# A change to a kernel

A Trainium2 kernel in Tile for eight cores. Each change is traced through the code before it is run; then its result is given, and at the end why.

## The inputs

From the reference program:

~~~python
kernel_name = 'mk_audio_tower_d1_tok_audfeat256_r4_b3420e'
~~~

The reference program's inputs, by name, type and shape, before any split over the cores:

~~~text
x: bfloat16 [64, 256, 128]
L0_tok_filt: bfloat16 [8, 128]
L0_tok_W_k: bfloat16 [1024, 64]
L0_tok_b_k: bfloat16 [64]
L0_attn_x_mix: bfloat16 [6, 64]
L0_attn_W_r: bfloat16 [64, 64]
L0_attn_W_k: bfloat16 [64, 64]
L0_attn_W_v: bfloat16 [64, 64]
L0_attn_W_o: bfloat16 [64, 64]
L0_attn_A_w: bfloat16 [64, 64]
L0_attn_B_w: bfloat16 [64, 64]
L0_attn_b_w: bfloat16 [64]
L0_attn_A_a: bfloat16 [64, 64]
L0_attn_B_a: bfloat16 [64, 64]
L0_attn_b_a: bfloat16 [64]
L0_attn_A_g: bfloat16 [64, 128]
L0_attn_B_g: bfloat16 [128, 64]
L0_attn_k_k: bfloat16 [64]
L0_attn_k_a: bfloat16 [64]
L0_attn_r_k: bfloat16 [64]
L0_attn_gn_w: bfloat16 [64]
L0_attn_gn_b: bfloat16 [64]
L0_ffn_gamma: bfloat16 [64]
L0_ffn_beta: bfloat16 [64]
L0_ffn_Wr: bfloat16 [64, 8]
L0_ffn_br: bfloat16 [8]
L0_ffn_W1: bfloat16 [8, 64, 128]
L0_ffn_b1: bfloat16 [8, 128]
L0_ffn_W2: bfloat16 [8, 128, 64]
L0_ffn_b2: bfloat16 [8, 64]
~~~

## The kernel

This version passes the check below.

~~~python
import numpy as np
import ml_dtypes
import concourse.bass as bass
from concourse import mybir
F32 = mybir.dt.float32
F16 = mybir.dt.float16
BF16 = mybir.dt.bfloat16
I32 = mybir.dt.int32
U16 = mybir.dt.uint16
ACT = mybir.ActivationFunctionType
OP = mybir.AluOpType
DECAY_SCALE = -0.6065306597126334
KSH = 56.0 * float(np.log(2.0))
NLEV = 7
def _bc(ap, dim, n):
    shape = list(ap.shape)
    shape[dim] = n
    return ap.broadcast_to(shape)
def input_shard_spec():
    return {"x": (("core_a", "core_b", "hbm"), None, None)}
def _consts():
    i = np.arange(128)
    ident = np.eye(128)
    half = (i[:, None] // 64) == (i[None, :] // 64)
    cblk = np.eye(128) - half / 64.0
    tri = (i[:, None] <= i[None, :]) * 1.0
    avg2 = np.zeros((128, 2))
    avg2[:64, 0] = 1 / 64.0
    avg2[64:, 1] = 1 / 64.0
    ones = np.full((128, 128), 1 / 128.0)
    blk = half * 1.0
    c64 = np.eye(64) - 1 / 64.0
    cdup = np.tile(c64, (2, 2))
    idup = np.tile(np.eye(64), (2, 2))
    d8 = (i[:, None] // 8 == np.arange(8)[None, :]) * 1.0
    pack = np.concatenate([ident, cblk, tri, ones, blk, cdup, idup, avg2, d8], axis=1).astype(np.float16)
    strict = (i[:, None] < i[None, :]) * 1
    incl = (i[:, None] <= i[None, :]) * 1
    maskA = np.concatenate([strict, incl, strict, incl], axis=1).astype(np.uint16)
    lev = []
    for n in range(NLEV):
        s = 1 << n
        j = np.array([c for c in range(128) if (c // s) % 2 == 0])
        m = ((i[:, None] // (2 * s)) == (j[None, :] // (2 * s))) & ((i[:, None] // s) % 2 == 1)
        lev.append(m.astype(np.uint16))
    masks = np.concatenate([maskA] + lev, axis=1)
    return pack, masks
def kernel(tc, ins, outs):
    nc = tc.nc
    out = outs[0]
    pack, masks = _consts()
    c_pack = nc.inline_tensor(pack, name="cpack")
    c_id = nc.inline_tensor(np.eye(128).astype(ml_dtypes.bfloat16), name="cid")
    c_mask = nc.inline_tensor(masks, name="cmask")
    A = lambda n: ins["L0_attn_" + n]
    Fn = lambda n: ins["L0_ffn_" + n]
    x = ins["x"]
    SHARE = {"he0": ("big", 2), "he1": ("big", 2)}
    for a, b in (("og", "t1"), ("sqo", "sqk"), ("sqh", "sqk"), ("h2s", "asb"), ("yg", "tw"), ("repa", "rep"),
                 ("repo", "rep"), ("reph", "rep"), ("gt6", "gt"), ("gt7", "gt"), ("svb", "gt"), ("sq", "sqk"), ("repk", "sgt")):
        SHARE[a] = (b, 1)
    for j in range(8):
        SHARE[f"zs{j // 4}{j % 4}"] = ("zs", 3)
    with tc.sbuf_pool(name="const", bufs=1) as cp, tc.sbuf_pool(name="work", bufs=1) as work, tc.psum_pool(
        name="ps0", bufs=3
    ) as pp0, tc.psum_pool(name="ps1", bufs=3) as pp1, tc.psum_pool(name="ps2", bufs=2) as pp2:
        pools = [pp0, pp1, pp2]
        def psq(q, shape, dt=F32):
            return pools[q].tile(shape, dt, name=f"ps{q}", tag=f"ps{q}")
        def ctile(shape, dt, name):
            return cp.tile(shape, dt, name=name)
        xtok = [ctile([128, 2, 4, 128], BF16, f"xtok{q}") for q in range(2)]
        def xload(q, eng):
            for hh in range(2):
                eng.dma_start(
                    out=xtok[q][:, hh], in_=x[4 * hh + 2 * q : 4 * hh + 2 * q + 2, :, :].flatten().rearrange("(p f) -> p f", p=128)
                )
        identb = ctile([128, 128], BF16, "identb")
        wk = ctile([128, 8, 64], BF16, "wk")
        filt = ctile([8, 128], BF16, "filt")
        cpk = ctile([128, pack.shape[1]], F16, "cpk")
        NBIG = 7
        ident, cblk, tri, ones128, blkc, cdup, idup = (cpk[:, 128 * k : 128 * k + 128] for k in range(NBIG))
        avg2f = cpk[:, 128 * NBIG : 128 * NBIG + 2]
        d8 = cpk[0:64, 128 * NBIG + 2 : 128 * NBIG + 10]
        wall = ctile([64, 8, 64], BF16, "wall")
        aat = ctile([64, 64], BF16, "aat")
        ba = ctile([64, 64], BF16, "ba")
        bsrc = ctile([64, 5, 64], BF16, "bsrc")
        mk = ctile([128, 512 + 64 * NLEV], U16, "mk")
        xload(0, nc.sync)
        nc.scalar.dma_start(out=identb[:], in_=c_id[:, :])
        nc.scalar.dma_start(out=filt[:], in_=ins["L0_tok_filt"][:, :])
        nc.scalar.dma_start(out=wk[:], in_=ins["L0_tok_W_k"][:, :].rearrange("(f d) k -> d f k", f=8))
        xload(1, nc.sync)
        nc.scalar.dma_start(out=cpk[:], in_=c_pack[:, :])
        nc.sync.dma_start(out=wall[:, 2], in_=A("W_k")[:, :])
        nc.sync.dma_start(out=wall[:, 1], in_=A("A_w")[:, :])
        nc.sync.dma_start(out=wall[:, 3], in_=A("W_v")[:, :])
        nc.sync.dma_start(out=aat[:], in_=A("A_a")[:, :])
        nc.sync.dma_start(out=ba[:], in_=A("B_a")[:, :])
        nc.sync.dma_start(out=wall[:, 0], in_=A("W_r")[:, :])
        nc.sync.dma_start(out=wall[:, 6:8], in_=A("A_g")[:, :].rearrange("k (g m) -> k g m", g=2))
        nc.sync.dma_start(out=bsrc[:, 0], in_=A("B_w")[:, :])
        nc.sync.dma_start(out=bsrc[:, 1:3], in_=A("B_g")[:, :].rearrange("(g k) m -> k g m", g=2))
        nc.sync.dma_start(out=bsrc[:, 3], in_=A("W_o")[:, :])
        nc.sync.dma_start(out=mk[:], in_=c_mask[:, :])
        NA = 9
        vrowa = ctile([NA, 128], BF16, "vrowa")
        vb = lambda ap: _bc(ap.unsqueeze(1), 1, 2)
        mix = A("x_mix")
        nc.gpsimd.dma_start(out=vrowa[0:4, :], in_=vb(mix[0:4, :]))
        nc.gpsimd.dma_start(out=vrowa[4:6, :], in_=vb(mix[3:5, :]))
        nc.gpsimd.dma_start(out=vrowa[6:8, :], in_=vb(_bc(mix[5:6, :], 0, 2)))
        nc.gpsimd.dma_start(out=vrowa[8:9, :], in_=vb(ins["L0_tok_b_k"][:].unsqueeze(0)))
        VN = [A("b_a"), A("k_k"), A("k_a"), A("r_k"), A("gn_w"), A("gn_b"), Fn("gamma"), Fn("beta")]
        NV = len(VN)
        vrow = ctile([NV, 128], BF16, "vrow")
        for k, v in enumerate(VN):
            nc.gpsimd.dma_start(out=vrow[k : k + 1, :], in_=vb(v[:].unsqueeze(0)))
        V_BA, V_KK, V_KA, V_RK, V_GW, V_GB, V_GAM, V_BET = range(NV)
        bwrow = ctile([128, 128], BF16, "bwrow")
        nc.gpsimd.dma_start(out=bwrow[:], in_=_bc(_bc(A("b_w")[:].unsqueeze(0).unsqueeze(1), 0, 128), 1, 2))
        w1 = ctile([128, 8, 128], BF16, "w1")
        w2 = ctile([128, 8, 64], BF16, "w2")
        b1r = ctile([8, 128], BF16, "b1r")
        w1bd = ctile([128, 2, 8, 128], F16, "w1bd")
        wr = ctile([128, 8], BF16, "wr")
        brb = ctile([128, 8], BF16, "brb")
        b2r = ctile([64, 64], BF16, "b2r")
        xT = [ctile([128, 2, 520], BF16, f"xT{q}") for q in range(2)]
        Asb = [work.tile([128, 4, 8, 128], F16, name=f"Asb{q}", tag=f"big_{q}", bufs=2) for q in range(2)]
        Esb = [[[ctile([128, 4, 128], F16, f"Esb{q}{hh}_{n}") for n in range(NLEV)] for hh in range(2)] for q in range(2)]
        XX = [[ctile([128, 1152], F16, f"XX{q}{hh}") for hh in range(2)] for q in range(2)]
        S0 = [ctile([128, 2, 128], BF16, f"S0{q}") for q in range(2)]
        E2 = [ctile([128, 4, 130], BF16, f"E2{q}") for q in range(2)]
        hs = [ctile([128, 2, 258], F16, f"hs{q}") for q in range(2)]
        hcp = [ctile([128, 512], F16, f"hcp{q}") for q in range(2)]
        xnb = [ctile([128, 512], F16, f"xn{q}") for q in range(2)]
        ygs_ = [ctile([128, 512], F16, f"ygs{q}") for q in range(2)]
        c2 = lambda t: t[:, 0:496].rearrange("p (a b) -> p a b", a=2)
        ysb = [[ctile([128, 4, 64], BF16, f"ysb{q}{hh}") for hh in range(2)] for q in range(2)]
        wbd = ctile([128, 2, 8, 128], F16, "wbd")
        bd = ctile([128, 5, 128], F16, "bd")
        kc = ctile([128, 2], F32, "kc")
        nc.vector.memset(xT[0][:, :, 512:520], 0.0)
        nc.vector.memset(xT[1][:, :, 512:520], 0.0)
        nc.vector.memset(kc[:, 0:1], KSH)
        nc.vector.memset(kc[:, 1:2], -KSH)
        for q in range(2):
            nc.vector.memset(hs[q][:, :, 0:1], 0.0)
        nc.vector.memset(wbd[:], 0.0)
        nc.vector.memset(bd[:], 0.0)
        id8 = work.tile([128, 1024], F16, name="id8", tag="ar_1", bufs=1)
        v8 = lambda t: t.rearrange("p (k i) -> p k i", i=128)
        def fill(q, hh):
            if hh == 0 and q == 0:
                nc.vector.tensor_copy(v8(id8[:]), _bc(identb[:].unsqueeze(1), 1, 8))
            nc.vector.tensor_copy(XX[q][hh][:, 0:1024], id8[:])
            for n in range(NLEV):
                nc.vector.tensor_copy(Esb[q][hh][n][:], v8(id8[:, 0:512]))
        filtT = ctile([128, 8], BF16, "filtT")
        wc = ctile([128, 8, 64], F16, "wc")
        def xtrans(q):
            for hh in range(2):
                tp = psq(q, [128, 4, 128], BF16)
                for j in range(4):
                    nc.tensor.transpose(tp[:, j], xtok[q][:, hh, j], identb[:])
                dst = xT[q][:, hh, 0:512].rearrange("d (p j) -> d j p", j=4)
                if hh == 0:
                    nc.vector.tensor_copy(dst, tp[:])
                else:
                    nc.scalar.copy(dst, tp[:])
        fps = psq(1, [128, 8], BF16)
        nc.tensor.transpose(fps[:], filt[:], identb[0:8, 0:8])
        nc.vector.tensor_copy(filtT[:], fps[:])
        nc.vector.tensor_tensor(out=wc[:], in0=wk[:], in1=_bc(filtT[:].unsqueeze(2), 2, 64), op=OP.mult)
        xtrans(0)
        avg2 = ctile([128, 2], BF16, "avg2")
        vec8 = ctile([128, NA], F32, "vec8")
        h_ = [work.tile([128, 512], F16, name=f"h_{q}", tag=f"h_{q}", bufs=1) for q in range(2)]
        def conv(q):
            hp = psq(q, [128, 512])
            for hh in range(2):
                for f in range(8):
                    nc.tensor.matmul(
                        hp[64 * hh : 64 * hh + 64], lhsT=wc[:, f], rhs=xT[q][:, hh, f : f + 512],
                        start=(f == 0), stop=(f == 7),
                    )
            nc.scalar.activation(h_[q][:], hp[:], ACT.Relu, bias=vec8[:, 8:9])
            nc.gpsimd.tensor_copy(c2(hcp[q]), h_[q][:].rearrange("p (a b) -> p a b", a=2)[:, :, 0:248])
        vps8 = psq(1, [128, NA], BF16)
        nc.tensor.transpose(vps8[:], vrowa[:], identb[0:NA, 0:NA])
        nc.vector.tensor_copy(vec8[:], vps8[:])
        conv(0)
        aps = psq(2, [64, 64], BF16)
        nc.tensor.transpose(aps[:], aat[:], identb[0:64, 0:64])
        aaT = ctile([64, 64], BF16, "aaT")
        nc.scalar.copy(aaT[:], aps[:])
        abps = psq(2, [64, 64])
        nc.tensor.matmul(abps[:], lhsT=aaT[:], rhs=ba[:], start=True, stop=True)
        vcab = ctile([64, 2, 64], F16, "vcab")
        nc.scalar.copy(vcab[:, 1], abps[:])
        nc.vector.tensor_copy(avg2[:], avg2f)
        rm = ctile([64, 2], F32, "rm")
        nc.vector.reduce_sum(rm[:, 0:1], wall[:, 3], axis=mybir.AxisListType.X)
        nc.vector.tensor_scalar(rm[:, 0:1], rm[:, 0:1], -1.0 / 64, None, OP.mult)
        nc.vector.tensor_scalar(vcab[:, 0], wall[:, 3], rm[:, 0:1], None, OP.add)
        wm = ctile([64, 2, 8, 64], F16, "wm")
        for lo, hi, src in ((0, 4, wall[:, 0:4]), (4, 6, vcab[:]), (6, 8, wall[:, 6:8])):
            nc.vector.tensor_tensor(
                out=wm[:, 1, lo:hi], in0=src, in1=_bc(vec8[0:64, lo:hi].unsqueeze(2), 2, 64), op=OP.mult
            )
            nc.vector.tensor_sub(wm[:, 0, lo:hi], src, wm[:, 1, lo:hi])
        vec = ctile([128, NV], F32, "vec")
        nkk = ctile([128, 4], F32, "nkk")
        col = lambda k: vec[:, k : k + 1]
        bsf = ctile([64, 5, 64], F16, "bsf")
        rkbd = ctile([128, 128], F16, "rkbd")
        ident32 = ctile([128, 128], F32, "ident32")
        def prep1():
            for d in range(2):
                wps = psq(2, [128, 8, 64])
                nc.tensor.matmul(
                    wps[:].rearrange("p a b -> p (a b)"), lhsT=cdup[0:64], rhs=wm[:, d].rearrange("p a b -> p (a b)"),
                    start=True, stop=True,
                )
                nc.vector.tensor_copy(wbd[0:64, d, :, 0:64], wps[0:64])
                nc.scalar.copy(wbd[64:128, d, :, 64:128], wps[64:128])
        def prep2():
            vps = psq(2, [128, NV], BF16)
            nc.tensor.transpose(vps[:], vrow[:], identb[0:NV, 0:NV])
            nc.vector.tensor_copy(vec[:], vps[:])
            nc.vector.tensor_scalar(nkk[:, 0:1], col(V_KK), -1.0, None, OP.mult)
            nc.vector.tensor_scalar(nkk[:, 1:2], col(V_KA), -0.5, 1.0, OP.mult, OP.add)
            nc.vector.tensor_scalar(nkk[:, 2:3], col(V_KA), 0.5, None, OP.mult)
            nc.vector.tensor_scalar(nkk[:, 3:4], col(V_BA), 0.5, None, OP.mult)
            nc.vector.reduce_sum(rm[:, 1:2], bsrc[:, 3], axis=mybir.AxisListType.X)
            nc.vector.tensor_scalar(rm[:, 1:2], rm[:, 1:2], -1.0 / 64, None, OP.mult)
            nc.vector.tensor_copy(bsf[:, 0:4], bsrc[:, 0:4])
            nc.vector.tensor_scalar(bsf[:, 4], bsrc[:, 3], rm[:, 1:2], None, OP.add)
            bps_ = psq(2, [128, 5, 64])
            nc.tensor.matmul(
                bps_[:].rearrange("p a b -> p (a b)"), lhsT=idup[0:64], rhs=bsf[:].rearrange("p a b -> p (a b)"),
                start=True, stop=True,
            )
            nc.vector.tensor_copy(bd[0:64, :, 0:64], bps_[0:64])
            nc.scalar.copy(bd[64:128, :, 64:128], bps_[64:128])
            nc.vector.tensor_copy(ident32[:], ident)
            nc.gpsimd.tensor_scalar(rkbd[:], blkc, col(V_RK), 0.0, OP.mult, OP.add)
        for q in range(2):
            nc.gpsimd.memset(Asb[q][:], 0.0)
            nc.gpsimd.memset(S0[q][:], 0.0)
            nc.gpsimd.memset(E2[q][:, :, 0:1], 2.0**56)
        for hh in range(2):
            sl = slice(64 * hh, 64 * hh + 64)
            nc.gpsimd.dma_start(out=w1[sl], in_=Fn("W1")[:, :, :].rearrange("e d h -> d e h"))
            nc.gpsimd.dma_start(out=wr[sl], in_=Fn("Wr")[:, :])
            nc.gpsimd.memset(w1bd[64 - 64 * hh : 128 - 64 * hh, hh], 0.0)
        nc.gpsimd.dma_start(out=w2[:], in_=Fn("W2")[:, :, :].rearrange("e h d -> h e d"))
        nc.gpsimd.dma_start(out=b1r[:], in_=Fn("b1")[:, :])
        nc.gpsimd.dma_start(out=brb[:], in_=_bc(Fn("br")[:].unsqueeze(0), 0, 128))
        nc.gpsimd.dma_start(out=b2r[:], in_=_bc(Fn("b2")[:, :].unsqueeze(0), 0, 8))
        for q in range(2):
            for t in (hcp[q], xnb[q], ygs_[q]):
                nc.gpsimd.memset(t[:, 496:512], 0.0)
        ffn = []
        def ffn_prep():
            for hh in range(2):
                sl = slice(64 * hh, 64 * hh + 64)
                nc.gpsimd.tensor_scalar(w1bd[sl, hh], w1[sl], vec[sl, V_GAM : V_GAM + 1], 0.0, OP.mult, OP.add)
            betb = ctile([128, 1], BF16, "betb")
            nc.vector.tensor_copy(betb[:], col(V_BET))
            bps = psq(2, [128, 8])
            for e in range(8):
                nc.tensor.matmul(bps[:, e : e + 1], lhsT=w1[0:64, e], rhs=betb[0:64], start=True, stop=True)
            b1ps = psq(2, [128, 8], BF16)
            nc.tensor.transpose(b1ps[:], b1r[:], identb[0:8, 0:8])
            b1s = ctile([128, 8], F32, "b1s")
            nc.vector.tensor_copy(b1s[:], b1ps[:])
            b1c = ctile([128, 8], F32, "b1c")
            nc.vector.tensor_tensor(out=b1c[:], in0=bps[:], in1=b1s[:], op=OP.add)
            betf = ctile([64, 128], BF16, "betf")
            nc.vector.tensor_copy(betf[:], _bc(betb[0:64], 1, 128))
            rps = psq(2, [128, 8])
            nc.tensor.matmul(rps[:], lhsT=betf[:], rhs=wr[0:64], start=True, stop=True)
            brc = ctile([128, 8], F32, "brc")
            nc.vector.tensor_tensor(out=brc[:], in0=rps[:], in1=brb[:], op=OP.add)
            wrbd = ctile([128, 2, 8], F16, "wrbd")
            nc.gpsimd.memset(wrbd[:], 0.0)
            for hh in range(2):
                sl = slice(64 * hh, 64 * hh + 64)
                nc.gpsimd.tensor_scalar(wrbd[sl, hh], wr[sl], vec[sl, V_GAM : V_GAM + 1], 0.0, OP.mult, OP.add)
            b2p = ctile([64, 8, 64], F16, "b2p")
            nc.gpsimd.tensor_tensor(
                out=b2p[:], in0=_bc(b2r[:].unsqueeze(1), 1, 8), in1=_bc(d8.unsqueeze(2), 2, 64), op=OP.mult
            )
            ffn.append((b1c, brc, wrbd, b2p))
        def stream(q):
            def ps(shape, dt=F32):
                return psq(q, shape, dt)
            def wt(shape, dt, name):
                tag, n = SHARE.get(name, (name, 1))
                return work.tile(shape, dt, name=f"{name}_{q}", tag=f"{tag}_{q}", bufs=n)
            def rsqrt_bc(sq, scale, eps, op, nm, wide=False):
                st = ps([128, 4, 2])
                for c in range(4):
                    nc.tensor.matmul(st[:, c], lhsT=sq[:, 128 * c : 128 * c + 128], rhs=avg2[:], start=True, stop=True)
                xx = wt([128, 8], F32, "nx" + nm)
                yy = wt([128, 8], F32, "ny" + nm)
                tt = wt([128, 8], F32, "nt" + nm)
                uu = wt([128, 8], F32, "nu" + nm)
                nc.vector.tensor_scalar(xx[:], st[:].rearrange("p a b -> p (a b)"), scale, eps, OP.mult, op)
                nc.vector.tensor_scalar(yy[:].bitcast(I32), xx[:].bitcast(I32), -0.5, 1597463007.0, OP.mult, OP.add)
                nc.vector.tensor_mul(tt[:], yy[:], yy[:])
                nc.vector.tensor_mul(tt[:], tt[:], xx[:])
                nc.vector.tensor_scalar(uu[:], tt[:], 0.375, -1.25, OP.mult, OP.add)
                nc.vector.tensor_mul(uu[:], uu[:], tt[:])
                rep = wt([128, 4, 2, 64], F32 if wide else F16, "rep" + nm)
                bb = lambda t: _bc(t[:].unsqueeze(2), 2, 64)
                nc.vector.scalar_tensor_tensor(
                    rep[:].rearrange("p a b c -> p (a b) c"), bb(uu), 1.875, bb(yy), OP.add, OP.mult
                )
                bc = ps([128, 512])
                for c in range(4):
                    nc.tensor.matmul(
                        bc[:, 128 * c : 128 * c + 128], lhsT=rep[:, c].rearrange("p a b -> p (a b)"),
                        rhs=ident32[:] if wide else ident, start=True, stop=True,
                    )
                return bc
            if q == 1:
                xtrans(1)
                conv(1)
            h = h_[q]
            hc = ps([128, 512])
            nc.tensor.matmul(hc[:], lhsT=cblk, rhs=h[:], start=True, stop=True)
            sq = wt([128, 512], BF16, "sq")
            nc.scalar.activation(sq[:], hc[:], ACT.Square)
            yield
            bc = rsqrt_bc(sq, 1.0, 1e-5, OP.add, "a")
            nc.vector.tensor_tensor(
                out=hs[q][:, :, 1:257], in0=h[:].rearrange("p (a b) -> p a b", a=2),
                in1=bc[:].rearrange("p (a b) -> p a b", a=2), op=OP.mult,
            )
            yield
            def proj(k, pq=q):
                pr = psq(pq, [128, 2, 256])
                nc.tensor.matmul(pr[:], lhsT=wbd[:, 0, k], rhs=hs[q][:, :, 1:257], start=True, stop=False)
                nc.tensor.matmul(pr[:], lhsT=wbd[:, 1, k], rhs=hs[q][:, :, 0:256], start=False, stop=True)
                return pr[:].rearrange("p a b -> p (a b)")
            pw = proj(1)
            tw = wt([128, 512], F16, "tw")
            nc.scalar.activation(tw[:], pw, ACT.Tanh)
            pk = proj(2)
            ksb = wt([128, 512], F16, "ksb")
            nc.scalar.copy(ksb[:], pk)
            sqk = wt([128, 512], BF16, "sqk")
            nc.scalar.activation(sqk[:], pk, ACT.Square, scale=col(V_KK))
            p2 = ps([128, 4, 128])
            for c in range(4):
                nc.tensor.matmul(p2[:, c], lhsT=tw[:, 128 * c : 128 * c + 128], rhs=bd[:, 0], start=True, stop=False)
                nc.tensor.matmul(p2[:, c], lhsT=ones128, rhs=bwrow[:], start=False, stop=True)
            sgt = wt([128, 4, 128], F32, "sgt")
            nc.scalar.activation(sgt[:], p2[:], ACT.Tanh, scale=0.5)
            sg = wt([128, 4, 128], F16, "sg")
            nc.vector.tensor_scalar(sg[:], sgt[:], 0.5, 0.5, OP.mult, OP.add)
            cum = ps([128, 4, 128])
            for c in range(4):
                nc.tensor.matmul(cum[:, c], lhsT=sg[:, c], rhs=tri, start=True, stop=True)
            E3 = wt([128, 512], BF16, "E3")
            nc.scalar.activation(E2[q][:, :, 1:129], cum[:], ACT.Exp, bias=kc[:, 0:1], scale=DECAY_SCALE)
            nc.scalar.activation(
                E3[:], cum[:].rearrange("p a b -> p (a b)"), ACT.Exp, bias=kc[:, 1:2], scale=-DECAY_SCALE
            )
            yield
            pa = proj(5)
            ath = wt([128, 512], F16, "ath")
            nc.scalar.activation(ath[:], pa, ACT.Tanh, bias=nkk[:, 3:4], scale=0.5)
            bck = rsqrt_bc(sqk, 64.0, 1e-24, OP.max, "k", wide=True)
            kkn = wt([128, 512], F16, "kkn")
            nc.vector.scalar_tensor_tensor(kkn[:], ksb[:], nkk[:, 0:1], bck[:], OP.mult, OP.mult)
            asb = wt([128, 512], F16, "asb")
            nc.vector.tensor_scalar(asb[:], ath[:], -0.5, -0.5, OP.mult, OP.add)
            t1 = wt([128, 512], F16, "t1")
            nc.vector.tensor_scalar(t1[:], ath[:], nkk[:, 2:3], nkk[:, 1:2], OP.mult, OP.add)
            aab = wt([128, 512], F16, "aab")
            nc.vector.tensor_mul(aab[:], kkn[:], asb[:])
            kf = wt([128, 512], F16, "kf")
            nc.vector.tensor_mul(kf[:], ksb[:], t1[:])
            bt = wt([128, 512], BF16, "bt")
            kt = wt([128, 512], BF16, "kt")
            ar = wt([128, 4, 2, 128], BF16, "ar")
            v4 = lambda t: t.rearrange("p (a b) -> p a b", a=4)
            nc.vector.tensor_mul(bt[:], aab[:], E3[:])
            nc.vector.tensor_mul(ar[:, :, 0], v4(kkn[:]), E2[q][:, :, 0:128])
            nc.vector.tensor_mul(kt[:], kf[:], E3[:])
            pr = proj(0)
            nc.vector.tensor_mul(ar[:, :, 1], v4(pr), E2[q][:, :, 1:129])
            def pairs(m, hh, pq):
                sl = slice(64 * hh, 64 * hh + 64)
                am = psq(pq, [128, 4, 128])
                src = bt if m < 2 else kt
                for c in range(2):
                    for p in range(2):
                        cg = 2 * p + c
                        nc.tensor.matmul(
                            am[:, 2 * c + p], lhsT=src[sl, 128 * cg : 128 * cg + 128], rhs=ar[sl, cg, m % 2],
                            start=True, stop=True,
                        )
                msk = _bc(mk[:, 128 * m : 128 * m + 128].unsqueeze(1), 1, 4)
                nc.vector.copy_predicated(Asb[q][:, m, 4 * hh : 4 * hh + 4], msk, am[:])
            pairs(0, 0, q)
            pairs(0, 1, q)
            rk = wt([128, 512], F16, "rk")
            nc.vector.tensor_mul(rk[:], pr, kf[:])
            yield
            side = sidework(q, proj, (rk, bt, kt), pairs)
            aux = {}
            def level(n, hh):
                s = 1 << n
                X = XX[q][hh]
                hv = lambda t, two: t.rearrange("p (a two s) -> p a two s", two=2, s=s)[:, :, two]
                pe = ps([128, 256])
                xh = hv(X[:, 0:512], 0)
                ns = 64 // s
                for b in range(4):
                    nc.tensor.matmul(
                        pe[:, 64 * b : 64 * b + 64], lhsT=Asb[q][:, 0, 4 * hh + b], rhs=xh[:, ns * b : ns * b + ns],
                        start=True, stop=True,
                    )
                E = Esb[q][hh][n][:].rearrange("p k i -> p (k i)")
                msk = _bc(mk[:, 512 + 64 * n : 576 + 64 * n].unsqueeze(1), 1, 4)
                eh = hv(E, 0)
                e4 = Esb[q][hh][n][:].rearrange("p k (a two s) -> p k a two s", two=2, s=s)[:, :, :, 0]
                nc.vector.copy_predicated(
                    e4, msk.rearrange("p k (a s) -> p k a s", s=s), pe[:].rearrange("p (k a s) -> p k a s", k=4, s=s)
                )
                last = n == NLEV - 1
                pxt = ps([128, 2, 256])
                xth = hv(X[:, 512:1024], 1)
                if not last:
                    for b in range(4):
                        nc.tensor.matmul(
                            pxt[:, 0, 64 * b : 64 * b + 64], lhsT=X[:, 512 + 128 * b : 640 + 128 * b],
                            rhs=eh[:, ns * b : ns * b + ns], start=True, stop=True,
                        )
                for b in range(4):
                    nc.tensor.matmul(
                        pxt[:, 1, 64 * b : 64 * b + 64], lhsT=E[:, 128 * b : 128 * b + 128],
                        rhs=xth[:, ns * b : ns * b + ns], start=True, stop=True,
                    )
                if last:
                    nc.scalar.copy(xth, pxt[:, 1].rearrange("p (a s) -> p a s", s=s))
                else:
                    w = X[:, 0 : 2 * (512 + s)].rearrange("p (w z) -> p w z", w=2)[:, :, 0:512]
                    w = w.rearrange("p w (a two s) -> p w a two s", two=2, s=s)[:, :, :, 0]
                    nc.scalar.copy(w, pxt[:].rearrange("p w (a s) -> p w a s", s=s))
            for n in range(NLEV):
                for hh in range(2):
                    level(n, hh)
                for _ in range(2):
                    aux.update(next(side, {}))
                yield
            for d in side:
                aux.update(d)
            Vt, ygb, ggw = aux["Vt"], aux["ygb"], aux["ggw"]
            bk, rsb0 = aux["bk"], aux["rsb0"]
            op_ = ps([128, 4, 128])
            for c in range(2):
                if c == 1:
                    rp = ps([128, 4, 64])
                    for p in range(2):
                        nc.tensor.matmul(
                            rp[:, 2 * p : 2 * p + 2].rearrange("p a b -> p (a b)"), lhsT=ar[:, 2 * p + c, 0], rhs=S0[q][:, p],
                            start=True, stop=True,
                        )
                        for hh in range(2):
                            nc.tensor.matmul(
                                rp[:, 2 * p + hh], lhsT=Asb[q][:, 2, 4 * hh + 2 * c + p],
                                rhs=Vt[:, 2 * p + c, 64 * hh : 64 * hh + 64], start=False, stop=True, skip_group_check=True,
                            )
                    rsb = wt([128, 4, 64], F16, "rsb1")
                    nc.vector.tensor_copy(rsb[:], rp[:])
                else:
                    rsb = rsb0
                up = ps([128, 4, 64])
                for p in range(2):
                    for hh in range(2):
                        b = hh * 4 + c * 2 + p
                        nc.tensor.matmul(up[:, 2 * p + hh], lhsT=XX[q][hh][:, 512 + 128 * (b % 4) : 640 + 128 * (b % 4)], rhs=rsb[:, 2 * p + hh], start=True, stop=True)
                un = wt([128, 4, 64], F16, f"un{c}")
                nc.vector.tensor_copy(un[:], up[:])
                if c == 0:
                    sp = ps([128, 2, 64])
                    for p in range(2):
                        for hh in range(2):
                            sl = slice(64 * hh, 64 * hh + 64)
                            nc.tensor.matmul(sp[sl, p], lhsT=bk[:, 2 * p, sl], rhs=un[:, 2 * p + hh], start=True, stop=False)
                            nc.tensor.matmul(sp[sl, p], lhsT=bk[:, 2 * p + 1, sl], rhs=Vt[:, 2 * p, sl], start=False, stop=True)
                    for hh in range(2):
                        sl = slice(64 * hh, 64 * hh + 64)
                        e2l = _bc(E2[q][sl].rearrange("k (p c) t -> k p c t", c=2)[:, :, 0, 128:129], 2, 64)
                        nc.vector.scalar_tensor_tensor(S0[q][sl, :, sl], sp[sl], 2.0**-56, e2l, OP.mult, OP.mult)
                for p in range(2):
                    cg = 2 * p + c
                    for hh in range(2):
                        b = hh * 4 + c * 2 + p
                        sl = slice(64 * hh, 64 * hh + 64)
                        nc.tensor.matmul(op_[sl, cg], lhsT=un[:, 2 * p + hh], rhs=Asb[q][:, 1, b], start=True, stop=False)
                        nc.tensor.matmul(op_[sl, cg], lhsT=Vt[:, cg, sl], rhs=Asb[q][:, 3, b], start=False, stop=True)
                    if c == 1:
                        nc.tensor.matmul(
                            op_[:, cg], lhsT=S0[q][:, p], rhs=ar[:, cg, 1], start=False, stop=True, skip_group_check=True
                        )
                yield
            opf = op_[:].rearrange("p a b -> p (a b)")
            sqo = wt([128, 512], BF16, "sqo")
            nc.scalar.activation(sqo[:], opf, ACT.Square)
            og = wt([128, 512], F16, "og")
            nc.vector.tensor_mul(og[:], opf, ggw[:])
            bco = rsqrt_bc(sqo, 1.0, 64e-5, OP.add, "o")
            yg = wt([128, 512], F16, "yg")
            nc.vector.tensor_mul(yg[:], og[:], bco[:])
            v2 = lambda t: t.rearrange("p (a b) -> p a b", a=2)[:, :, 0:248]
            nc.gpsimd.tensor_add(c2(ygs_[q]), v2(yg[:]), v2(ygb[:]))
            yield
            h2 = ps([128, 512])
            nc.tensor.matmul(h2[:], lhsT=cblk, rhs=h[:], start=True, stop=False)
            nc.tensor.matmul(h2[:], lhsT=bd[:, 4], rhs=ygb[:], start=False, stop=False)
            nc.tensor.matmul(h2[:], lhsT=bd[:, 4], rhs=yg[:], start=False, stop=True)
            sqh = wt([128, 512], BF16, "sqh")
            nc.scalar.activation(sqh[:], h2[:], ACT.Square)
            h2s = wt([128, 512], F16, "h2s")
            nc.scalar.copy(h2s[:], h2[:])
            bch = rsqrt_bc(sqh, 256.0 * (1.0 + 1e-5), 256e-10, OP.add, "h")
            nc.vector.scalar_tensor_tensor(c2(xnb[q]), v2(h2s[:]), 16.0, v2(bch[:]), OP.mult, OP.mult)
            yield
            b1c, brc, wrbd, b2p = ffn[0]
            xnf, hcf, ygf = xnb[q][:], hcp[q][:], ygs_[q][:]
            def tok(ap, j):
                return ap.rearrange("k (t j) -> k t j", j=4)[:, :, j]
            NT = 128
            heb = {}
            ypb = {}
            def z1(hh, es):
                if hh not in heb:
                    heb[hh] = wt([128, 8, 512], BF16, f"he{hh}")
                sl = slice(64 * hh, 64 * hh + 64)
                for e in es:
                    zp = ps([128, 512])
                    nc.tensor.matmul(zp[:], lhsT=w1bd[:, hh, e], rhs=xnf, start=True, stop=True)
                    nc.scalar.activation(heb[hh][:, e], zp[:], ACT.Gelu, bias=b1c[:, e : e + 1])
            lp = ps([NT, 8, 8])
            for hh in range(2):
                for j in range(4):
                    nc.tensor.matmul(lp[:, 4 * hh + j], lhsT=tok(xnf, j), rhs=wrbd[:, hh], start=True, stop=True)
            lg = wt([NT, 8, 8], F32, "lg")
            nc.vector.tensor_tensor(out=lg[:], in0=lp[:], in1=_bc(brc[0:NT].unsqueeze(1), 1, 8), op=OP.add)
            top = wt([NT, 8, 8], F32, "top")
            for k in range(8):
                nc.vector.max(top[:, k], lg[:, k])
            dlt = wt([NT, 8], F32, "dlt")
            nc.vector.tensor_sub(dlt[:], top[:, :, 1], top[:, :, 0])
            th = wt([NT, 8], F32, "th")
            nc.scalar.activation(th[:], dlt[:], ACT.Tanh, scale=0.5)
            z1(0, (0, 1))
            yield
            ww2 = wt([NT, 8], F32, "ww2")
            nc.vector.tensor_scalar(ww2[:], th[:], 0.5, 0.5, OP.mult, OP.add)
            g1 = wt([NT, 8, 8], F32, "g1")
            g2 = wt([NT, 8, 8], F32, "g2")
            wf = wt([NT, 8, 8], F32, "wf")
            wf16 = wt([NT, 8, 8], F16, "wf16")
            b8 = lambda ap: _bc(ap, 2, 8)
            nc.vector.tensor_tensor(out=g1[:], in0=lg[:], in1=b8(top[:, :, 0:1]), op=OP.is_ge)
            nc.vector.tensor_tensor(out=g2[:], in0=lg[:], in1=b8(top[:, :, 1:2]), op=OP.is_ge)
            nc.vector.tensor_tensor(out=g1[:], in0=g1[:], in1=b8(th[:].unsqueeze(2)), op=OP.mult)
            nc.vector.tensor_tensor(out=g1[:], in0=b8(ww2[:].unsqueeze(2)), in1=g1[:], op=OP.subtract)
            nc.vector.tensor_tensor(out=wf[:], in0=g1[:], in1=g2[:], op=OP.mult)
            nc.gpsimd.tensor_copy(wf16[:], wf[:])
            z1(0, (2, 3))
            yield
            wtp = ps([64, NT], F16)
            nc.tensor.transpose(wtp[:], wf16[:].rearrange("p a b -> p (a b)"), ident[0:NT, 0:NT])
            wT = wt([64, NT], F16, "wT")
            nc.vector.tensor_copy(wT[:], wtp[:])
            z1(0, (4, 5))
            yield
            z1(0, (6, 7))
            yield
            def z2(hh, j):
                sl = slice(64 * hh, 64 * hh + 64)
                if j == 0:
                    ypb[hh] = psq(2, [NT, 4, 64])
                    nc.tensor.matmul(
                        ypb[hh][:].rearrange("p a b -> p (a b)"), lhsT=wT[:],
                        rhs=b2p[:, 4 * hh : 4 * hh + 4].rearrange("p a b -> p (a b)"), start=True, stop=True,
                    )
                yp = ypb[hh]
                zz = ps([NT, 8, 64])
                for e in range(8):
                    nc.tensor.matmul(
                        zz[:, e], lhsT=tok(heb[hh][:, e], j), rhs=w2[:, e], start=True, stop=True
                    )
                zs = wt([NT, 8, 64], F16, f"zs{hh}{j}")
                nc.vector.tensor_tensor(
                    out=zs[:], in0=zz[:], in1=_bc(wf[:, 4 * hh + j].unsqueeze(2), 2, 64), op=OP.mult
                )
                mm = lambda lhsT, rhs: nc.tensor.matmul(
                    yp[:, j], lhsT=lhsT, rhs=rhs, start=False, stop=True, skip_group_check=True
                )
                mm(tok(hcf, j), ident[:, sl])
                mm(tok(ygf, j), bd[:, 3, sl])
                for e in range(8):
                    mm(ident[0:NT, 0:NT], zs[:, e])
                if j == 3:
                    nc.vector.tensor_copy(ysb[q][hh][0:NT], yp[:])
            for j in range(4):
                z1(1, (2 * j, 2 * j + 1))
                z2(0, j)
                yield
            for j in range(4):
                z2(1, j)
                yield
        def sidework(q, proj_, rk, pairs):
            def ps(shape, dt=F32):
                return psq(2, shape, dt)
            def wt(shape, dt, name):
                tag, n = SHARE.get(name, (name, 1))
                return work.tile(shape, dt, name=f"{name}_{q}", tag=f"{tag}_{q}", bufs=n)
            def proj(k):
                return proj_(k, 2)
            bt, kt = rk[1], rk[2]
            pvt = ps([128, 4, 128])
            for c in range(4):
                p, cc = divmod(c, 2)
                o = 128 * cc
                nc.tensor.matmul(pvt[:, c], lhsT=hs[q][:, p, 1 + o : 129 + o], rhs=wbd[:, 0, 4], start=True, stop=False)
                nc.tensor.matmul(pvt[:, c], lhsT=hs[q][:, p, o : 128 + o], rhs=wbd[:, 1, 4], start=False, stop=True)
            Vt = wt([128, 4, 128], F16, "Vt")
            nc.scalar.copy(Vt[:], pvt[:])
            yield {"Vt": Vt}
            pairs(2, 0, 2)
            yield {}
            pairs(2, 1, 2)
            yield {}
            tb = ps([128, 4, 128], BF16)
            for p in range(2):
                o = 256 * p
                nc.tensor.transpose(tb[:, 2 * p], bt[:, o : o + 128], identb[:])
                nc.tensor.transpose(tb[:, 2 * p + 1], kt[:, o : o + 128], identb[:])
            bk = wt([128, 4, 128], BF16, "bk")
            nc.scalar.copy(bk[:], tb[:])
            yield {"bk": bk}
            rp = ps([128, 4, 64])
            for p in range(2):
                for hh in range(2):
                    nc.tensor.matmul(
                        rp[:, 2 * p + hh], lhsT=Asb[q][:, 2, 4 * hh + p], rhs=Vt[:, 2 * p, 64 * hh : 64 * hh + 64],
                        start=True, stop=True,
                    )
            rsb = wt([128, 4, 64], F16, "rsb0")
            nc.vector.tensor_copy(rsb[:], rp[:])
            yield {"rsb0": rsb}
            pairs(1, 0, 2)
            yield {}
            pairs(1, 1, 2)
            yield {}
            pairs(3, 0, 2)
            yield {}
            pairs(3, 1, 2)
            yield {}
            gl = []
            for k in (6, 7):
                pg = proj(k)
                gt = wt([128, 512], F16, f"gt{k}")
                nc.scalar.activation(gt[:], pg, ACT.Tanh, scale=0.5)
                gs = wt([128, 512], F16, f"gs{k}")
                nc.gpsimd.tensor_scalar(gs[:], gt[:], 0.5, 0.5, OP.mult, OP.add)
                gl.append(gs)
                yield {}
            gp = ps([128, 512])
            nc.tensor.matmul(gp[:], lhsT=bd[:, 1], rhs=gl[0][:], start=True, stop=False)
            nc.tensor.matmul(gp[:], lhsT=bd[:, 2], rhs=gl[1][:], start=False, stop=True)
            gsb = wt([128, 512], F16, "gsb")
            nc.scalar.copy(gsb[:], gp[:])
            ggw = wt([128, 512], F16, "ggw")
            nc.gpsimd.tensor_scalar(ggw[:], gsb[:], col(V_GW), 0.0, OP.mult, OP.add)
            yield {"ggw": ggw}
            pv = proj(3)
            vsb = wt([128, 512], F16, "vsb")
            nc.scalar.copy(vsb[:], pv)
            yield {}
            sps = ps([128, 512])
            nc.tensor.matmul(sps[:], lhsT=rkbd[:], rhs=rk[0][:], start=True, stop=True)
            sv = wt([128, 512], F16, "sv")
            nc.vector.tensor_mul(sv[:], sps[:], vsb[:])
            svb = wt([128, 512], F16, "svb")
            nc.gpsimd.tensor_scalar(svb[:], sv[:], 1.0, col(V_GB), OP.mult, OP.add)
            ygb = wt([128, 512], F16, "ygb")
            nc.gpsimd.tensor_mul(ygb[:], svb[:], gsb[:])
            yield {"ygb": ygb}
        live = [stream(0), stream(1)]
        def run(q, n):
            for _ in range(n):
                if next(live[q], None) is not None:
                    pass
        run(0, 1)
        prep1()
        run(0, 1)
        prep2()
        fill(0, 0)
        fill(0, 1)
        run(0, 3)
        ffn_prep()
        run(1, 2)
        fill(1, 0)
        fill(1, 1)
        run(0, 3)
        run(1, 2)
        run(0, 4)
        run(1, 4)
        run(0, 4)
        run(1, 7)
        run(0, 100)
        run(1, 100)
        every = [[ctile([128, 8, 256], BF16, f"every{q}{hh}") for hh in range(2)] for q in range(2)]
        ov = out[:, :, :].rearrange("(r g s) t c -> g r (s t c)", r=8, g=4).rearrange("g r (p f) -> g p r f", p=124)
        order = [(0, 0), (0, 1), (1, 0), (1, 1)]
        with tc.collective(
            replica_groups=[list(range(8))], shared_outs=[every[q][hh][:] for q, hh in order], sems=4
        ) as cc:
            for k, (q, hh) in enumerate(order):
                cc.remote_dma_broadcast_einops(
                    every[q][hh][:], ysb[q][hh][:].rearrange("p j c -> p (j c)"), remote_sem=cc.sems[k],
                    repeat="R p f -> S p R f",
                )
            for k, (q, hh) in enumerate(order):
                cc.wait_inc(cc.sems[k], 16, acquire=[every[q][hh][:]])
        for k, (q, hh) in enumerate(order):
            eng = (nc.sync, nc.scalar)[k % 2]
            eng.dma_start(out=ov[2 * hh + q], in_=every[q][hh][0:124])
~~~

## The check

Each version is built for the chip and then run in the instruction-level simulator with its race detector on. The run must end, and the outputs must be finite and agree with the reference within bounds. A version can fail by a data race, a semaphore race, a deadlock, NaN or inf, wrong values, a read of memory that it has not written, or a refusal by the build. The simulator fills memory that was never written with NaN and refuses most reads of bytes that still belong to an earlier tile. Tile gives a tile its slot at its first write; tiles of one tag take their slots in the order in which the code first writes them, while other ready work may be reordered; a deadlock over slots is found when the kernel is built.

## Change 1, to the kernel above

~~~diff
--- before.py
+++ after.py
@@ -154,11 +154,12 @@
         id8 = work.tile([128, 1024], F16, name="id8", tag="ar_1", bufs=1)
         v8 = lambda t: t.rearrange("p (k i) -> p k i", i=128)
         def fill(q, hh):
+            eng = nc.vector if q == 0 else nc.gpsimd
             if hh == 0 and q == 0:
                 nc.vector.tensor_copy(v8(id8[:]), _bc(identb[:].unsqueeze(1), 1, 8))
-            nc.vector.tensor_copy(XX[q][hh][:, 0:1024], id8[:])
+            eng.tensor_copy(XX[q][hh][:, 0:1024], id8[:])
             for n in range(NLEV):
-                nc.vector.tensor_copy(Esb[q][hh][n][:], v8(id8[:, 0:512]))
+                eng.tensor_copy(Esb[q][hh][n][:], v8(id8[:, 0:512]))
         filtT = ctile([128, 8], BF16, "filtT")
         wc = ctile([128, 8, 64], F16, "wc")
         def xtrans(q):
@@ -249,9 +250,11 @@
             nc.vector.tensor_copy(ident32[:], ident)
             nc.gpsimd.tensor_scalar(rkbd[:], blkc, col(V_RK), 0.0, OP.mult, OP.add)
         for q in range(2):
-            nc.gpsimd.memset(Asb[q][:], 0.0)
+            nc.gpsimd.memset(Asb[q][:, 0], 0.0)
             nc.gpsimd.memset(S0[q][:], 0.0)
             nc.gpsimd.memset(E2[q][:, :, 0:1], 2.0**56)
+        for m in range(1, 4):
+            nc.gpsimd.memset(Asb[0][:, m], 0.0)
         for hh in range(2):
             sl = slice(64 * hh, 64 * hh + 64)
             nc.gpsimd.dma_start(out=w1[sl], in_=Fn("W1")[:, :, :].rearrange("e d h -> d e h"))
@@ -480,7 +483,7 @@
                                 rhs=Vt[:, 2 * p + c, 64 * hh : 64 * hh + 64], start=False, stop=True, skip_group_check=True,
                             )
                     rsb = wt([128, 4, 64], F16, "rsb1")
-                    nc.vector.tensor_copy(rsb[:], rp[:])
+                    nc.scalar.copy(rsb[:], rp[:])
                 else:
                     rsb = rsb0
                 up = ps([128, 4, 64])
@@ -489,7 +492,7 @@
                         b = hh * 4 + c * 2 + p
                         nc.tensor.matmul(up[:, 2 * p + hh], lhsT=XX[q][hh][:, 512 + 128 * (b % 4) : 640 + 128 * (b % 4)], rhs=rsb[:, 2 * p + hh], start=True, stop=True)
                 un = wt([128, 4, 64], F16, f"un{c}")
-                nc.vector.tensor_copy(un[:], up[:])
+                nc.scalar.copy(un[:], up[:])
                 if c == 0:
                     sp = ps([128, 2, 64])
                     for p in range(2):
@@ -550,6 +553,7 @@
                     zp = ps([128, 512])
                     nc.tensor.matmul(zp[:], lhsT=w1bd[:, hh, e], rhs=xnf, start=True, stop=True)
                     nc.scalar.activation(heb[hh][:, e], zp[:], ACT.Gelu, bias=b1c[:, e : e + 1])
+            z1(0, (0, 1))
             lp = ps([NT, 8, 8])
             for hh in range(2):
                 for j in range(4):
@@ -559,11 +563,11 @@
             top = wt([NT, 8, 8], F32, "top")
             for k in range(8):
                 nc.vector.max(top[:, k], lg[:, k])
+            z1(0, (2, 3))
             dlt = wt([NT, 8], F32, "dlt")
             nc.vector.tensor_sub(dlt[:], top[:, :, 1], top[:, :, 0])
             th = wt([NT, 8], F32, "th")
             nc.scalar.activation(th[:], dlt[:], ACT.Tanh, scale=0.5)
-            z1(0, (0, 1))
             yield
             ww2 = wt([NT, 8], F32, "ww2")
             nc.vector.tensor_scalar(ww2[:], th[:], 0.5, 0.5, OP.mult, OP.add)
@@ -578,16 +582,14 @@
             nc.vector.tensor_tensor(out=g1[:], in0=b8(ww2[:].unsqueeze(2)), in1=g1[:], op=OP.subtract)
             nc.vector.tensor_tensor(out=wf[:], in0=g1[:], in1=g2[:], op=OP.mult)
             nc.gpsimd.tensor_copy(wf16[:], wf[:])
-            z1(0, (2, 3))
+            z1(0, (4, 5))
+            yield
+            z1(0, (6, 7))
             yield
             wtp = ps([64, NT], F16)
             nc.tensor.transpose(wtp[:], wf16[:].rearrange("p a b -> p (a b)"), ident[0:NT, 0:NT])
             wT = wt([64, NT], F16, "wT")
             nc.vector.tensor_copy(wT[:], wtp[:])
-            z1(0, (4, 5))
-            yield
-            z1(0, (6, 7))
-            yield
             def z2(hh, j):
                 sl = slice(64 * hh, 64 * hh + 64)
                 if j == 0:
@@ -597,7 +599,7 @@
                         rhs=b2p[:, 4 * hh : 4 * hh + 4].rearrange("p a b -> p (a b)"), start=True, stop=True,
                     )
                 yp = ypb[hh]
-                zz = ps([NT, 8, 64])
+                zz = psq((2, q)[j % 2], [NT, 8, 64])
                 for e in range(8):
                     nc.tensor.matmul(
                         zz[:, e], lhsT=tok(heb[hh][:, e], j), rhs=w2[:, e], start=True, stop=True
@@ -660,7 +662,7 @@
                         start=True, stop=True,
                     )
             rsb = wt([128, 4, 64], F16, "rsb0")
-            nc.vector.tensor_copy(rsb[:], rp[:])
+            nc.scalar.copy(rsb[:], rp[:])
             yield {"rsb0": rsb}
             pairs(1, 0, 2)
             yield {}
@@ -707,11 +709,14 @@
                     pass
         run(0, 1)
         prep1()
+        run(1, 1)
         run(0, 1)
         prep2()
+        run(0,1)
         fill(0, 0)
         fill(0, 1)
-        run(0, 3)
+        run(1,1)
+        run(0, 2)
         ffn_prep()
         run(1, 2)
         fill(1, 0)
@@ -721,7 +726,7 @@
         run(0, 4)
         run(1, 4)
         run(0, 4)
-        run(1, 7)
+        run(1, 6)
         run(0, 100)
         run(1, 100)
         every = [[ctile([128, 8, 256], BF16, f"every{q}{hh}") for hh in range(2)] for q in range(2)]
~~~

### Trace

1. Hunks in order.
 - `fill`: copies for q=1 move to `nc.gpsimd`; touches `XX[1]`, `Esb[1]` and reads `id8` (tag `ar_1`).
 - Memsets: `Asb[q][:]` becomes `Asb[q][:, 0]` for both q, plus `Asb[0][:, m]` for m=1..3.
 - `rsb1`, `un0`, `un1` and `rsb0` are evacuated from PSUM by `nc.scalar.copy`.
 - `z1(0, ...)` calls move earlier; the `wtp`/`wT` block moves after the last of them.
 - `zz` alternates between pool 2 (j even) and pool q (j odd).
 - The driver reorders `run` calls: stream 1 gets two early single steps, and `run(1, 7)` becomes `run(1, 6)`.

2. `fill` on GpSimd. `id8`, `XX[1][hh]` and `Esb[1][hh][n]` are SBUF fp16 tiles, so no PSUM operand reaches GpSimd; the Trainium skill's PSUM page forbids only PSUM there. Sizes match: 1024 columns, then [128,4,128]. The operands are legal.

3. Driver steps. The first four yields of `stream` come after `sq`, after `hs`, after `E3`, and after `rk`. `ar` and `pairs(0, ...)` lie before the fourth. Stream 1 now gets step 1, step 2, then `run(1, 2)`, which is steps 3 and 4, and only then `fill(1, 0)` and `fill(1, 1)`. Previously the fills preceded steps 3 and 4.

4. Does `ar` of stream 1 deadlock with `id8`? Both use tag `ar_1` with one buffer. `ar`'s first write needs `id8` released, and that release needs the fill(1) copies written later in the code. Those copies read only `id8` and write `XX[1]` and `Esb[1]`, const tiles that no earlier instruction touches. They depend on nothing from `ar`, so they are ready work that may be scheduled ahead of the stalled `ar` write. `id8`'s own first write, in `fill(0, 0)`, precedes `ar`'s in the code. The wait has a way forward and no cycle is visible. The levels of stream 1 start at step 5, after the fills in code order, so the data is there.

5. Early steps of stream 1. Step 1 runs `xtrans(1)`, `conv(1)`, `hc` and `sq`. `wc`, `vec8`, `identb`, `cpk` and `xtok[1]` are all written earlier in the code. Step 2 uses `avg2` and `hs[1]`, whose column 0 is memset. Steps 3 and 4 need `wbd`, `bd`, `vec` and `nkk`, produced by `prep1` and `prep2`, both earlier. Stream 0's step 3 now follows `prep2` directly, and `fill(0, ...)` comes before its step 5. Nothing is read ahead of its writer here.

6. Counts. Stream 0: 1+1+1+2+3+4+4=16, then 100; before it was 1+1+3+3+4+4=16. Stream 1: 1+1+2+2+4+6=16, before 2+2+4+7=15. Step 16 is the first FFN segment, which needs `ffn[0]`, appended by `ffn_prep`. The final `run(·, 100)` exhausts both generators.

7. Scalar evacuations. `rp` and `up` are fp32 PSUM tiles and the outputs are fp16 in SBUF; the ScalarE may read PSUM and write SBUF. The shapes [128,4,64] agree.

8. FFN move. `z1(0, ...)` covers (0,1), (2,3), (4,5), (6,7), so all eight slices of `heb[0]` are written before `z2(0, 0)`. `wT` is written before `z2`, its only reader. `wf16` is produced one segment earlier. Order holds.

9. `zz` in pool 2. That pool has two buffers. In `z2(0, 0)`, `ypb[0]` is written first and keeps one slot to j=3; `zz` takes the other and is freed once `zs` has read it. j=1 uses pool q, j=2 reuses the second slot. `ypb[1]` is first written after that, taking whichever slot frees first. `zz` is released without needing a later pool-2 tile, so no circular wait arises. [128,8,64] fp32 is 2 KiB, one bank.

10. Memsets. Before, each `Asb[q]` [128,4,8,128] was zeroed in full. Now `Asb[0]` has m=0 and m=1..3 zeroed, but `Asb[1]` has only m=0. Who else writes `Asb[1][:, 1:4]`? Only `nc.vector.copy_predicated(Asb[q][:, m, 4 * hh : 4 * hh + 4], msk, am[:])`. Its masks come from `strict = i < j` and `incl = i <= j`: for m=2, row 127 has no true column at all; for m=1 and 3, row 127 has only column 127. A predicated copy leaves the rest of the destination unchanged.

11. Could those bytes be finite from an earlier tile? `Asb[1]` has tag `big_1` with two buffers; the other users, `he0` and `he1`, are first written in the FFN, much later. The slot is in its first use. The unmasked elements therefore hold the NaN fill.

12. Are they read? Stream 1's `sidework` runs `lhsT=Asb[q][:, 2, 4 * hh + p]` for `rp`, a full 128×128 operand with `rhs=Vt[...]`. Contraction runs over partitions, so output row 0 takes partitions 0..127 of column 0; under `strict`, column 0 is unmasked in every partition. NaN times `Vt`, even a zero, stays NaN. Column 127 still has partition 127 unmasked. Every output row of `rp` thus includes a NaN term. `nc.scalar.copy(rsb[:], rp[:])` carries it to `rsb0`, then `up`, `un0`, `sp`, `S0[1]` and `op_`. The m=1 and m=3 reads in `op_` add more NaN.

13. Does a later line close it? No other memset names `Asb[1]`, and stream 0's loop names `Asb[0]` literally. It is not closed.

14. Weighing. Steps 4 and 9 hold the only slot risks, and both find forward progress. The certain fault is the missing zeroing of `Asb[1][:, 1:4]`, met on every schedule at stream 1's `rp` matmuls. The bytes belong to the live tile and no earlier one, so the read should deliver the NaN fill instead of an earlier tile's data; a report as a read of unwritten memory is the nearest alternative. The forecast is NaN appearing in stream 1's state path and half the output.

Verdict before the run: it produces NaN or inf (chance of passing: 3 in 100).

### Result

The version read memory that it had not written, or went out of bounds.

~~~text
concourse.bass_interp.WorkerFailure: Worker process crashed during simulation: 1 (exit code 1), 2 (exit code 1), 3 (exit code 1), 4 (exit code 1), 5 (exit code 1), 6 (exit code 1), 7 (exit code 1), 8 (exit code 1)
Worker 1 raised RuntimeError: Attempt to read data for sbuf tensor Asb1_165 (id: 30) accessed memory that's partially uninitialized
(The other workers' errors are in this exception's `raised`, and on stderr.)
~~~

## Trying a fix

Steps 10 to 13 found this fault. The message's `Asb1_165` (id: 30) is `Asb[1]`, the tile whose `m` = 1..3 lost its zeroing; "partially uninitialized" fits predicated writes alone. The repair must zero those three blocks before `copy_predicated`, and the `m` loop already does so for `Asb[0]`.

~~~diff
--- before.py
+++ after.py
@@ -256,4 +256,5 @@
         for m in range(1, 4):
             nc.gpsimd.memset(Asb[0][:, m], 0.0)
+            nc.gpsimd.memset(Asb[1][:, m], 0.0)
         for hh in range(2):
             sl = slice(64 * hh, 64 * hh + 64)
~~~

All four `m` blocks of both `Asb` tiles are then zeroed before `pairs` in code order, and Tile orders the overlapping writes and reads. No tile or buffer is added. The build got past the shared slot of `id8` and `ar`; three more GpSimd instructions could shift its schedule, a small risk. The moved FFN segments and the pool 2 `zz` tiles may not have run before the stop, but their order and slots look sound. A pass is expected. Chance of passing: 91 in 100.

The patched version passed the check.

The pass confirms that the three added memsets per kernel cure the fault in the simulator; the patched version was not run on a chip. Every `Asb[1]` block is now zeroed before `pairs` writes it, and the rest of the change stays. Taken back is only the dropped zeroing: the memsets of `Asb[1]` for `m` = 1..3 again precede the W1 loads in code order. The moved FFN segments ran only together with the other hunks.

## Why change 1 failed

The rule that decides the case comes from the check: a version can fail by a read of memory that it has not written. A matmul that takes a whole 128×128 block as `lhsT` also reads the elements that a predicated copy left out. Before the change, `nc.gpsimd.memset(Asb[q][:], 0.0)` covered them for both q.

By the code a chip would be harmed too (not run): the matmul contracts over all 128 partitions, so leftover bytes would enter the sums.

The trace in hindsight. The trace's forecast missed, although its cause was right: it expected NaN, and the simulator refused the read. Steps 10 to 12 decided the cause.

Step 14, "the read should deliver the NaN fill", is false: the run stopped with a RuntimeError at the read, which the step kept only as "the nearest alternative". Step 12's chain through `rsb0` to `op_` was therefore never reached.

Step 8, "`wf16` is produced one segment earlier", is false: two yields now stand between `wf16` and `wtp`, so it is two segments; the order holds.

The patched version keeps the `ar_1` order and the pool-2 `zz`. Its pass settles the doubts of steps 4 and 9 for the build and simulator.

To carry over. When a whole-tile memset is split per slice and per stream, list the slices that each stream still has zeroed; a predicated copy does not write the elements that its mask leaves out, so something else must write them before a matmul reads them.
